# A change to a kernel

A Trainium2 kernel in raw Bass. Each change is traced through the code before it is run; then its result is given, and at the end why.

## The inputs

From the reference program:

~~~python
kernel_name = 'mk_audio_tower_d1_tok_aud1d512_r4_067c72'
~~~

The reference program's inputs, by name, type and shape:

~~~text
x: float32 [32, 40000]
L0_ffn_Wq: float32 [512, 128]
L0_ffn_bq: float32 [512]
L0_ffn_ln_g: float32 [64]
L0_ffn_ln_b: float32 [64]
L0_ffn_keys0: float32 [64, 32]
L0_ffn_keys1: float32 [64, 32]
L0_ffn_expert_down: float32 [4096, 128]
L0_ffn_expert_up: float32 [4096, 128]
~~~

## The kernel

This version passes the check below. Parts that the changes do not touch are left out, as marked.

~~~python
from contextlib import ExitStack
import numpy as np
import concourse.bass as bass
from concourse import mybir
F32 = mybir.dt.float32
BF16 = mybir.dt.bfloat16
U32 = mybir.dt.uint32
ALU = mybir.AluOpType
ACT = mybir.ActivationFunctionType
AX = mybir.AxisListType
D = 128
B, LEN = 32, 40000
NF = LEN // D + 1
TAIL = LEN - (NF - 1) * D
PAIRS = B // 2
PT = 2 * NF
NT = 5
START = [0, 128, 256, 384, PT - 128]
NTILES = PAIRS * NT
CH = [(0, 128), (128, 128), (256, NF - 256)]
H, QD, HALF, KEYS, TOP = 8, 64, 32, 64, 16
CAND = [(0, 1, 16, 0), (1, 1, 8, 16), (2, 2, 5, 24), (4, 4, 3, 34), (8, 8, 1, 46)]
NC = 54
NC8 = 38
FOLD = [(slice(34, 38), 0, 12), (slice(38, 42), 0, 8), (slice(42, 46), 0, 4), (slice(50, 54), 0, 4),
        (slice(46, 50), 1, 4), (slice(32, 34), 1, 12)]
NX, NY = 32, 4
NS = 4
NG, NQ = 4, 32
PICKED = -1000.0
SHIFT = 64.0
BASE = 768.0
RING = [0, 1, 0, 1, 2]
F_USES = [
    ["xT0", "hc0", "xnT0", "S00", "S02", "S11", "O0", "hT0", "P00", "P02", "VT0", "P10", "P12", "VT1", "ST1"],
    ["xT1", "hc1", "xnT1", "S01", "S10", "S12", "O1", "hT1", "P01", "P03", "P11", "P13", "VAR", "ST0"],
]
READ = {"VAR": ("stat_full", 1, 1), "ST0": ("stdT_full", 2, 1), "ST1": ("stdT_full", 2, 2)}
for _b in range(2):
    READ[f"xT{_b}"] = ("xT_copied", 2, _b + 1)
    READ[f"hc{_b}"] = ("hcs_full", 2, _b + 1)
    READ[f"xnT{_b}"] = ("xnT_copied", 2, _b + 1)
    READ[f"O{_b}"] = ("h2c_full", 2, _b + 1)
    READ[f"VT{_b}"] = ("vt_full", 2, _b + 1)
    READ[f"hT{_b}"] = ("hidTn_full", 2, _b + 1)
    for _c in range(3):
        READ[f"S{_b}{_c}"] = ("e_full", 6, 3 * _b + _c + 1)
    for _c in range(4):
        READ[f"P{_b}{_c}"] = ("sq_full", 8, 4 * _b + _c + 1)
def ring_use(k, t):
    return 2 * k + t // 2 if t < NT - 1 else k
def after(eng, sem, value):
    if isinstance(value, int) and value <= 0:
        return
    eng.wait_ge(sem, value)
def exists(k, t, lag):
    return not isinstance(k, int) or 0 <= NT * k + t - lag < NTILES
def build(nc, x, Wq, bq, ln_g, ln_b, keys0, keys1, down, up, ident_d, dct_d, indc_d, sel_d, row8_d, sel3_d, out):
    h2_dram = nc.dram_tensor("h2_scratch", [B * NF, D], F32).ap()
    out_rows = out.rearrange("b f d -> (b f) d")
    ctx = ExitStack()
    with ctx:
        def sb(name, shape, dt=F32):
            return ctx.enter_context(nc.sbuf_tensor(name, shape, dt))
        def pb(name, shape):
            return ctx.enter_context(nc.psum_tensor(name, shape, F32))
        def sem(name):
            return ctx.enter_context(nc.semaphore(name))
        ident = sb("ident", [128, 128])
# ... lines 70 to 81 left out
        WK = sb("WK", [128, 1024])
        bKs = sb("bKs", [81, 1024], BF16)
        WB = indc[:, 4, 24:40]
        Bc2 = sb("Bc2", [128, 16])
        C2 = sb("C2", [128, 2])
        gcol = sb("gcol", [128, 1])
        gsq = sb("gsq", [128, 1])
        bqc = sb("bqc", [128, 4])
        wmean = sb("wmean", [128, H])
        bmean = sb("bmean", [128, H])
        kin = sb("kin", [64, 2, HALF])
        ksq = sb("ksq", [64, 2, HALF])
        kss = sb("kss", [64, 2])
        kxh = sb("kxh", [64, 2])
        ky = sb("ky", [64, 2])
        ka = sb("ka", [64, 2])
        KB = sb("KB", [128, 256])
        DT = sb("DT", [128, 128])
        upR = sb("upR", [128, NY, D])
        xin = sb("xin", [128, 2, 3, D])
        xT = sb("xT", [128, PT])
        hcs = sb("hcs", [128, 2, 3, D + 1])
        xns = sb("xns", [128, 2, 3, D + 1])
        xnT = xT
        E = sb("E", [128, 2, 3, NF])
        h2c = sb("h2c", [128, 2, 3, D])
        h2n = sb("h2n", [128, 2, 3, D])
        hid = sb("hid", [128, 2, 3, D])
        hidTn = sb("hidTn", [128, PT])
        hidT = sb("hidT", [128, NT, 128])
        sq = sb("sq", [128, 4, PT])
        statT = sb("statT", [40, PT])
        rden = sb("rden", [128, 6])
        ss = [sb(f"ss{i}", [128, 6]) for i in (1, 2)]
        sv = [sb(f"sv{i}", [128, 6]) for i in (1, 2)]
        sxh = [sb(f"sxh{i}", [128, 6]) for i in (1, 2)]
        sy = [sb(f"sy{i}", [128, 6]) for i in (1, 2)]
        sa = sb("sa", [128, 40])
        v3 = sb("v3", [128, 40])
        xh3 = sb("xh3", [128, 40])
        y3 = sb("y3", [128, 40])
        std = sb("std", [128, 40])
        sdr = sb("sdr", [128, 40])
        one = sb("one", [128, 40])
        stdin = sb("stdin", [128, NT, 3, 3, 9], BF16)
        stdT = sb("stdT", [81, NT, 128], BF16)
        nA = sb("nA", [128, 80])
        nB = sb("nB", [128, 80])
        nC = sb("nC", [128, 80])
        nw = sb("nw", [128, 80])
        n2 = sb("n2", [128, 80])
        xh4 = sb("xh4", [128, 80])
        na = sb("na", [128, 80])
# ... lines 135 to 159 left out
        alpha = sb("alpha", [128, 3, 2, 128, NQ], BF16)
        WD = sb("WD", [128, 3, 3 * NY, NQ])
        ws = sb("ws", [128, NY, NQ])
        GL = sb("GL", [128, NY, NT, NQ])
        G = sb("G", [128, NY, NQ])
# ... lines 165 to 174 left out
        row8 = spare[0:9, 2560:3072]
        bm1 = spare[0:9, 3072:3584]
        down_in = spare[:, 3584:3712]
        spare1 = alpha[:, 1, :, :, :].rearrange("p a m q -> p (a m q)").bitcast(F32)
        WgN = spare1[:, 0:512].rearrange("p (c d) -> p c d", c=4)
        BmT = spare1[:, 512:548].rearrange("p (c h) -> p c h", c=4)
        tmpb = spare1[:, 1024:1536]
        bkr = spare1[0:9, 1536:2560]
        sel3 = spare1[0:9, 2560:2803]
        WgT = spare1[:, 2880:3392]
        Bm = spare1[0:9, 3392:3904]
        gB = spare1[:, 3904:3968]
        bB = spare1[:, 3968:4032]
        spare2 = alpha[:, 2, :, :, :].rearrange("p a m q -> p (a m q)")
        bk = spare2[0:9, 0:3072].rearrange("p (j n) -> p j n", j=3)
        sel3b = spare2[0:9, 3072:3315].rearrange("p (j n) -> p j n", j=3)
        bsq = spare1[:, 2816:2880]
        SC = pb("SC", [128, 1024])
        U = pb("U", [128, 512])
        EB = pb("EB", [128, 512])
        STE = EB[:, 0:256]
        QB = [pb(f"QB{i}", [128, 512]) for i in range(2)]
        FO = QB[1][:, 384:512]
        FB = [pb(f"FB{i}", [128, 512]) for i in range(2)]
        names = """loaded head_loaded xin_zeroed zeroed wqT_full bmean_full wmean_full wcT_full bqc_in_full gbq_full bm_half bqT_full kss_part
            knewton kn_full kbT_full dT_full weights_ready x_full xT_copied ss1_full
            guess1 guess2 guess3 guess4 kguess newton1 xn_full xnT_copied e_full rden_full h2c_full ss2_full newton2 h2_full
            hid_full hidTn_full sq_full v3_full newton3 std_full stdT_full hidT_full
            inner_full gelu_full gl_full hcs_full scores_full sraw_full eb_full
            rn_steps halves_full vs_full cs_full idxf_full ci_full c2_full zexp_full m_full wexp_full zs_full
            rz_full wz_full y_full st_full w1_full rest1_full w2_full rest2_full w3_full his_full lo_full
            beta_full alpha_full bw_full quads_full wd_full ws_steps g_full gd_full fo_full fin_full
            top_chain cand_chain identb_full wgn_psum wgn_full wk_psum wk_full bk_steps bks_psum bks_full
            wb_steps stat_full vt_full std_steps nrm_steps n2_steps """.split()
        s = {n: sem(n) for n in names}
        h2_stored = [sem(f"h2_stored{b}") for b in range(2)]
        out_stored = [sem(f"out_stored{i}") for i in range(3)]
        res_full = [sem(f"res_full{i}") for i in range(3)]
        f_full = [sem("f0_full"), sem("f1_full")]
        def f_use(name):
            bank = 0 if name in F_USES[0] else 1
            return bank, F_USES[bank].index(name)
        def f_claim(eng, name, j):
            b, i = f_use(name)
            what, per, at = READ[F_USES[b][i - 1]]
            after(eng, s[what], per * (j if i else j - 1) + at)
            return FB[b]
        def f_wait(eng, name, j):
            b, i = f_use(name)
            eng.wait_ge(f_full[b], len(F_USES[b]) * j + i + 1)
            return FB[b]
        def drive(eng, slot, front, late):
            for t in range(-1, NT):
# ... lines 228 to 235 left out
            def pair(k, fronts):
                for t in range(NT):
                    for p in range(4):
                        slot(k, t, p)
                        if fronts > 0:
                            front(k + 1, t, p)
                        if fronts > 1 and t == NT - 1 and p >= 2:
                            front(k + 2, -1, p)
# ... lines 244 to 250 left out
        def _(sp):
# ... lines 252 to 279 left out
            def front(j, t, p):
                if (t, p) == (2, 0):
                    if not isinstance(j, int) or j + 1 < PAIRS:
                        load_x(j + 1)
                if (t, p) in ((2, 1), (2, 2)):
                    b = p - 1
                    row = (2 * j + b) * NF
                    sp.wait_ge(s["h2_full"], 2 * j + b + 1)
                    sp.dma_start(h2_dram[bass.ds(row, 256), :].rearrange("(c p) d -> p c d", c=2),
                                 h2n[:, b, 0:2, :]).then_inc(h2_stored[b], 16)
                    sp.dma_start(h2_dram[bass.ds(row + 256, NF - 256), :],
                                 h2n[0:NF - 256, b, 2, :]).then_inc(h2_stored[b], 16)
# ... lines 292 to 312 left out
            drive(sp, slot, front, lambda t, p: None)
            for i, uses in enumerate((2 * PAIRS, 2 * PAIRS, PAIRS)):
                sp.wait_ge(out_stored[i], 16 * uses + 16)
        @block.tensor
        def _(pe):
            mm = nc.tensor.matmul
            def transposes(name, j, src, rows_done):
                b = int(name[-1])
                bank = f_claim(pe, name, j)
                rows_done()
                for c, (st, n) in enumerate(CH):
                    last = nc.tensor.transpose(bank[:, st:st + n], src[0:n, b, c, 0:D], ident[0:n, 0:n])
                last.then_inc(f_full[f_use(name)[0]], 1)
            def front(j, t, p):
# ... lines 327 to 331 left out
                if (t, p) == (-1, 3):
                    for b in range(2):
                        bank = f_claim(pe, f"hc{b}", j)
                        pe.wait_ge(s["xT_copied"], 2 * j + b + 1)
                        for c, (st, n) in enumerate(CH):
                            last = mm(bank[0:n, 129 * c:129 * c + 129], xT[:, NF * b + st:NF * b + st + n], dct[:],
                                      start=True, stop=True)
                        last.then_inc(f_full[b], 1)
                if (t, p) == (0, 3):
                    for b in range(2):
                        transposes(f"xnT{b}", j, xns, lambda: pe.wait_ge(s["xn_full"], 2 * j + b + 1))
                if (t, p) in ((0, 3), (1, 0)):
                    b = t
                    for c, (st, n) in enumerate(CH):
                        name = f"S{b}{c}"
                        bank = f_claim(pe, name, j)
                        pe.wait_ge(s["xnT_copied"], 2 * j + b + 1)
                        mm(bank[0:n, 0:NF], xnT[:, NF * b + st:NF * b + st + n], xnT[:, NF * b:NF * b + NF],
                           start=True, stop=True).then_inc(f_full[f_use(name)[0]], 1)
                if (t, p) == (1, 1):
                    for b in range(2):
                        bank = f_claim(pe, f"O{b}", j)
                        pe.wait_ge(s["e_full"], 6 * j + 3 * b + 3)
                        for c, (si, ni) in enumerate(CH):
                            for cj, (sj, nj) in enumerate(CH):
                                last = mm(bank[0:ni, 129 * c:129 * c + 129], E[0:nj, b, cj, si:si + ni],
                                          xns[0:nj, b, cj, :], start=(cj == 0), stop=(cj == 2))
# ... lines 359 to 394 left out
            def inner(k):
                pe.wait_ge(s["sraw_full"], NT * k + NT)
                for y in range(NY):
                    at = 160 * y if y < 3 else 512
                    for g in range(NG):
                        w = DT[:, y:128:NY]
                        last = mm(SC[32 * g:32 * g + 32, at:at + 160], w, hidT[:, :, NQ * g:NQ * g + NQ], start=True, stop=True)
                last.then_inc(s["inner_full"], 1)
            def scores(k1, t1):
                pe.wait_ge(s["hidT_full"], k1 + 1)
                pe.wait_ge(s["stdT_full"], 2 * k1 + 2)
                after(pe, s["sraw_full"], NT * k1 + t1)
                after(pe, s["gelu_full"], k1)
                for half in range(2):
                    cols = slice(512 * half, 512 * half + 512)
                    mm(SC[:, cols], hidT[:, t1, :], WK[:, cols], start=True, stop=False)
                    last = mm(SC[:, cols], stdT[:, t1, :], bKs[:, cols], start=False, stop=True)
                last.then_inc(s["scores_full"], 1)
            def rows(src, eye, dst, end):
                for a in range(2):
                    last = mm(dst[:, 128 * a:128 * a + 128], src[:, 16 * a:16 * a + 16, :].rearrange("p c h -> p (c h)"),
                              eye[:], start=(a == 0), stop=False, skip_group_check=True)
                for i, (cells, a, row) in enumerate(FOLD):
                    w = H * (cells.stop - cells.start)
                    last = mm(dst[8 * row:8 * row + w, 128 * a:128 * a + 128],
                              src[:, cells, :].rearrange("p c h -> p (c h)"), eye[:], start=False,
                              stop=(end and i == len(FOLD) - 1), skip_group_check=True)
                return last
            def less(buf, i):
                return mm(U[:, 0:256], minusb[:], wp[:, buf, i, :], start=False, stop=(i == 1), skip_group_check=True)
# ... lines 425 to 463 left out
            def late(t, p):
# ... lines 465 to 470 left out
                if (t, p) == (1, 2):
# ... lines 472 to 478 left out
                    last.then_inc(s["kbT_full"], 1)
                    pe.wait_ge(s["weights_ready"], 5)
                if (t, p) == (1, 3):
                    for c in range(4):
# ... lines 483 to 507 left out
        def _(act):
            A = nc.scalar.activation
            def setup():
                act.wait_ge(s["kbT_full"], 1)
                A(KB[:], SC[:, 0:256], ACT.Copy).then_inc(s["weights_ready"], 1)
                act.wait_ge(s["dT_full"], 1)
                A(DT[:], QB[0][:, 0:128], ACT.Copy).then_inc(s["weights_ready"], 1)
                act.wait_ge(s["bqT_full"], 1)
                A(bqc[:], QB[1][:, 0:4], ACT.Copy).then_inc(s["weights_ready"], 1)
                A(identb[:], ident[:], ACT.Copy).then_inc(s["identb_full"], 1)
                A(minusb[:], ident[:], ACT.Copy, scale=-1.0).then_inc(s["identb_full"], 1)
                act.wait_ge(s["weights_ready"], 5)
                act.wait_ge(s["zeroed"], 2)
                A(sel3b[:].rearrange("p j n -> p (j n)"), sel3[:], ACT.Copy).then_inc(s["identb_full"], 1)
            def guess(p, x_, scale, bias, sem_, value):
                A(p, x_, ACT.Ln, scale=scale, bias=bias).then_inc(sem_, 1)
                act.wait_ge(sem_, value)
                A(p, p, ACT.Exp, scale=-0.5).then_inc(sem_, 1)
            def row_guess(i, j):
                sem_ = s["guess1"] if i == 0 else s["guess2"]
                act.wait_ge(s["ss1_full"] if i == 0 else s["ss2_full"], 2 * j + 2)
                guess(sxh[i][:], ss[i][:], (2.0 * D) ** (2.0 / 3.0) / D, cmin[:, 1:2], sem_, 3 * j + 1)
                A(sv[i][:], ss[i][:], ACT.Identity, bias=cmin[:, 0:1]).then_inc(sem_, 1)
            def squares(dst, src, over, b, done):
                for c, (st, n) in enumerate(CH):
                    last = A(over[0:n, b, c, 0:D], src(c, n), ACT.Square, accum_out=dst[0:n, 3 * b + c:3 * b + c + 1])
                last.then_inc(done, 1)
                return last
            def front(j, t, p):
                if (t, p) == (-1, 3):
                    if j == 0:
                        act.wait_ge(s["zeroed"], 2)
                    for b in range(2):
                        bank = f_wait(act, f"xT{b}", j)
                        A(xT[:, NF * b:NF * b + NF], bank[:, 0:NF], ACT.Copy).then_inc(s["xT_copied"], 1)
                if (t, p) == (0, 0):
                    for b in range(2):
                        bank = f_wait(act, f"hc{b}", j)
                        squares(ss[0], lambda c, n: bank[0:n, 129 * c:129 * c + D], xns, b, s["ss1_full"])
                    row_guess(0, j)
                    for b in range(2):
                        bank = f_wait(act, f"hc{b}", j)
                        after(act, s["h2c_full"], 2 * j + b - 1)
                        A(hcs[:, b, 0:2, :], bank[:, 0:258].rearrange("p (c d) -> p c d", c=2), ACT.Copy)
                        n = CH[2][1]
                        A(hcs[0:n, b, 2, :], bank[0:n, 258:387], ACT.Copy).then_inc(s["hcs_full"], 1)
                if (t, p) == (0, 2):
                    act.wait_ge(s["newton1"], 4 * j + 4)
                    act.wait_ge(s["hcs_full"], 2 * j + 2)
                    for b in range(2):
                        for c, (st, n) in enumerate(CH):
                            last = A(xns[0:n, b, c, 0:D], hcs[0:n, b, c, 0:D], ACT.Copy,
                                     scale=sy[0][0:n, 3 * b + c:3 * b + c + 1])
                        last.then_inc(s["xn_full"], 1)
                if (t, p) == (0, 3):
                    for b in range(2):
                        bank = f_wait(act, f"xnT{b}", j)
                        A(xnT[:, NF * b:NF * b + NF], bank[:, 0:NF], ACT.Copy).then_inc(s["xnT_copied"], 1)
                if (t, p) in ((0, 3), (1, 0)):
                    b = t
                    after(act, s["gl_full"], j - 1)
                    for c, (st, n) in enumerate(CH):
                        name = f"S{b}{c}"
                        bank = f_wait(act, name, j)
                        A(E[0:n, b, c, :], bank[0:n, 0:NF], ACT.Exp, bias=cneg64[0:n, :]).then_inc(s["e_full"], 1)
                if (t, p) == (2, 0):
                    for b in range(2):
                        act.wait_ge(s["h2c_full"], 2 * j + b + 1)
                        squares(ss[1], lambda c, n: h2c[0:n, b, c, :], hid, b, s["ss2_full"])
                    row_guess(1, j)
                    for b in range(2):
                        after(act, h2_stored[b], 32 * j)
                        for c, (st, n) in enumerate(CH):
                            last = A(h2n[0:n, b, c, :], h2c[0:n, b, c, :], ACT.Identity, bias=hcs[0:n, b, c, D:D + 1])
                        last.then_inc(s["h2_full"], 1)
                if (t, p) == (2, 1):
                    act.wait_ge(s["newton2"], 4 * j + 4)
                    for b in range(2):
                        for c, (st, n) in enumerate(CH):
                            last = A(hid[0:n, b, c, :], h2c[0:n, b, c, :], ACT.Copy,
                                     scale=sy[1][0:n, 3 * b + c:3 * b + c + 1])
                        last.then_inc(s["hid_full"], 1)
                if (t, p) == (2, 2):
                    for b in range(2):
                        bank = f_wait(act, f"hT{b}", j)
                        A(hidTn[:, NF * b:NF * b + NF], bank[:, 0:NF], ACT.Copy).then_inc(s["hidTn_full"], 1)
                if (t, p) in ((2, 2), (3, 0)):
                    b = t - 2
                    for c in range(4):
                        bank = f_wait(act, f"P{b}{c}", j)
                        A(sq[:, c, NF * b:NF * b + NF], bank[:, 0:NF], ACT.Square, bias=bqc[:, c:c + 1]
                          ).then_inc(s["sq_full"], 1)
                if (t, p) in ((2, 3), (3, 1)):
                    b = t - 2
                    bank = f_wait(act, f"VT{b}", j)
                    after(act, s["stat_full"], j)
                    A(statT[:, NF * b:NF * b + NF], bank[0:40, 0:NF], ACT.Copy).then_inc(s["vt_full"], 1)
                if (t, p) == (3, 3):
                    act.wait_ge(s["v3_full"], j + 1)
                    guess(xh3[:], v3[:], 2.0 ** (2.0 / 3.0), 0.0, s["guess3"], 2 * j + 1)
                if (t, p) == (4, 0):
                    act.wait_ge(s["hidTn_full"], 2 * j + 2)
                    A(hidT[:, 0:4, :].rearrange("p t c -> p (t c)"), hidTn[:, 0:512], ACT.Copy)
                    A(hidT[:, 4, :], hidTn[:, START[4]:PT], ACT.Copy).then_inc(s["hidT_full"], 1)
                if (t, p) == (4, 0):
                    bank = f_wait(act, "ST0", j)
                    A(stdT[:, 0:4, :], bank[0:81, :].rearrange("p (t c) -> p t c", t=4), ACT.Copy).then_inc(s["stdT_full"], 1)
                    bank = f_wait(act, "ST1", j)
                    A(stdT[:, 4, :], bank[0:81, 0:128], ACT.Copy).then_inc(s["stdT_full"], 1)
            def slot(k, t, p):
                n = NT * k + t
                if p == 0 and exists(k, t, 2):
# ... lines 620 to 623 left out
                    after(act, s["y_full"], n - 2)
                    A(m[:], c2[:], ACT.Relu, scale=-1.0, bias=cpick[:]).then_inc(s["m_full"], 1)
                    after(act, s["wz_full"], n - 2)
                    A(wexp[:], cs[:, buf, :, :], ACT.Exp).then_inc(s["wexp_full"], 1)
                if p == 0 and exists(k, t, 3):
                    buf = RING[(t - 3) % NT]
                    act.wait_ge(s["st_full"], n - 2)
                    after(act, s["bw_full"], n - 4)
                    A(wp[:, buf, 0, :], U[:, 0:256], ACT.Copy).then_inc(s["w1_full"], 1)
                if p == 1 and exists(k, t, 5):
                    act.wait_ge(s["g_full"], n - 4)
                    for g in range(NG):
                        r = slice(32 * g, 32 * g + 32)
                        last = A(Gd[r, :, 32 * g:32 * g + 32], G[r, :, :], ACT.Copy)
                    last.then_inc(s["gd_full"], 1)
                if p == 0 and exists(k, t, 1):
# ... lines 640 to 653 left out
                if p == 3 and t == 0 and exists(k, 0, 0):
                    act.wait_ge(s["n2_steps"], 2 * k + 2)
                    guess(xh4[:], n2[:], 2.0 ** (2.0 / 3.0), 0.0, s["guess4"], 2 * k + 1)
                if p == 3 and t == NT - 1 and exists(k, 0, 0):
                    act.wait_ge(s["gelu_full"], k + 1)
                    after(act, s["g_full"], NT * k)
                    A(GL[:].rearrange("p y t q -> p (y t q)"), GLn, ACT.Copy).then_inc(s["gl_full"], 1)
                if p == 1 and exists(k, t, -1):
                    buf = RING[(t + 1) % NT]
                    act.wait_ge(s["scores_full"], n + 2)
                    after(act, s["halves_full"], n)
                    A(sraw[:, buf, :], SC[:], ACT.Copy).then_inc(s["sraw_full"], 1)
                if p == 1 and exists(k, t, 3):
                    act.wait_ge(s["rest1_full"], n - 2)
                    A(wp[:, RING[(t - 3) % NT], 1, :], U[:, 0:256], ACT.Copy).then_inc(s["w2_full"], 1)
                if p == 2 and exists(k, t, 3):
                    act.wait_ge(s["rest2_full"], n - 2)
                    A(wp[:, RING[(t - 3) % NT], 2, :], U[:, 0:256], ACT.Copy).then_inc(s["w3_full"], 1)
                if exists(k, t, 4):
                    act.wait_ge(s["quads_full"], 4 * (n - 4) + p + 1)
                if p == 3 and exists(k, t, 5):
                    buf = RING[t]
                    act.wait_ge(s["fo_full"], n - 4)
                    act.wait_ge(out_stored[buf], 16 * ring_use(k - 1, t) + 16)
                    A(ofin[:, buf, :], FO, ACT.Copy).then_inc(s["fin_full"], 1)
                if exists(k, t, 4):
                    if p == 0:
                        after(act, s["ws_steps"], 2 * (n - 5))
                    blocks = QB[p % 2][:, 0:384].rearrange("p (u s g) -> p s u g", u=8, g=NG)
                    for g in range(NG):
                        r = slice(32 * g, 32 * g + 32)
                        last = A(WD[r, RING[(t - 4) % NT], :, 8 * p:8 * p + 8], blocks[r, :, :, g], ACT.Copy)
                    last.then_inc(s["wd_full"], 1)
            def late(t, p):
                if (t, p) == (0, 3):
                    act.wait_ge(s["kss_part"], 3)
                    guess(kxh[:], kss[:], 2.0 ** (2.0 / 3.0), 0.0, s["kguess"], 1)
                if (t, p) == (1, 3):
                    setup()
                if (t, p) == (2, 0):
                    act.wait_ge(s["wgn_psum"], 1)
                    A(WgN[:].rearrange("p c d -> p (c d)"), U[:], ACT.Copy)
                    A(BmT[:].rearrange("p c h -> p (c h)"), EB[:, 0:36], ACT.Copy).then_inc(s["wgn_full"], 1)
                if (t, p) == (2, 1):
                    act.wait_ge(s["wk_psum"], 1)
                    A(WK[:], SC[:], ACT.Copy).then_inc(s["wk_full"], 1)
                if (t, p) == (3, 1):
                    act.wait_ge(s["bks_psum"], 1)
                    A(bKs[:], SC[0:81, :], ACT.Copy).then_inc(s["bks_full"], 1)
            drive(act, slot, front, late)
        @block.gpsimd
        def _(pool):
            tt = nc.gpsimd.tensor_tensor
            def step(out_, x_, p, a, lead, sem_, base):
                tt(a, p, p, ALU.mult).then_inc(sem_, 1)
                pool.wait_ge(sem_, base + 1)
                tt(a, a, x_, ALU.mult).then_inc(sem_, 1)
                pool.wait_ge(sem_, base + 2)
                tt(a, lead, a, ALU.subtract).then_inc(sem_, 1)
                pool.wait_ge(sem_, base + 3)
                tt(out_, p, a, ALU.mult).then_inc(sem_, 1)
            def setup():
                nc.gpsimd.memset(xin[:], 0.0).then_inc(s["xin_zeroed"], 1)
                nc.gpsimd.memset(ss[0][:], 1.0)
                nc.gpsimd.memset(ss[1][:], 1.0)
                nc.gpsimd.memset(clead[:], 1.5 * 2.0 ** (1.0 / 3.0))
                nc.gpsimd.memset(crow[:], 1.5 * (2.0 * D) ** (1.0 / 3.0))
                nc.gpsimd.memset(cmin[:, 0:1], D * 1e-5)
                nc.gpsimd.memset(cmin[:, 1:2], 1e-5 * (2.0 * D) ** (2.0 / 3.0))
                nc.gpsimd.memset(one[:], 1.0)
                nc.gpsimd.memset(kp[:], 0.0).then_inc(s["zeroed"], 1)
                nc.gpsimd.memset(xns[:], 1.0)
                nc.gpsimd.memset(stdin[:], 0.0)
                nc.gpsimd.memset(Gd[:], 0.0)
                nc.gpsimd.memset(cneg64[:], -SHIFT)
                nc.gpsimd.memset(cpick[:], PICKED + 1.0)
                for c in range(NS):
                    nc.gpsimd.memset(cdig[:, c:c + 1], BASE - float(NY * NX // NS * c))
                nc.gpsimd.memset(cquart[:], -0.75).then_inc(s["zeroed"], 1)
                pool.wait_ge(s["zeroed"], 2)
                nc.gpsimd.memset(stdin[:, :, 0, :, 8:9], 1.0)
            def late(t, p):
                if (t, p) == (0, 3):
                    pool.wait_ge(s["kss_part"], 3)
                    pool.wait_ge(s["kguess"], 2)
                    step(ky[:], kss[:], kxh[:], ka[:], clead[0:64, 0:2], s["knewton"], 0)
            def front(j, t, p):
                if (t, p) == (0, 2):
                    pool.wait_ge(s["guess1"], 3 * j + 3)
                    step(sy[0][:], sv[0][:], sxh[0][:], sa[:, 0:6], crow[:], s["newton1"], 4 * j)
                if (t, p) == (2, 0):
                    pool.wait_ge(s["guess2"], 3 * j + 3)
                    step(sy[1][:], sv[1][:], sxh[1][:], sa[:, 0:6], crow[:], s["newton2"], 4 * j)
                if (t, p) == (3, 3):
                    pool.wait_ge(s["v3_full"], j + 1)
                    pool.wait_ge(s["guess3"], 2 * j + 2)
                    step(y3[:], v3[:], xh3[:], sa[:], clead[:, 0:40], s["newton3"], 4 * j)
                    pool.wait_ge(s["newton3"], 4 * j + 4)
                    tt(std[:], v3[:], y3[:], ALU.mult).then_inc(s["std_steps"], 1)
                    def parts(i):
                        return stdin[:, :, i, :, 0:H]
                    def thrice(a):
                        return a.rearrange("p (t h) -> p t h", t=NT).unsqueeze(2).to_broadcast([128, NT, 3, H])
                    by_tile = "p (t h) -> p t h"
                    pool.wait_ge(s["std_steps"], 5 * j + 1)
                    tt(parts(0), thrice(std[:]), thrice(one[:]), ALU.mult).then_inc(s["std_steps"], 1)
                    pool.wait_ge(s["std_steps"], 5 * j + 2)
                    tt(sdr[:].rearrange(by_tile, t=NT), std[:].rearrange(by_tile, t=NT), parts(0)[:, :, 0, :],
                       ALU.subtract).then_inc(s["std_steps"], 1)
                    pool.wait_ge(s["std_steps"], 5 * j + 3)
                    tt(parts(1), thrice(sdr[:]), thrice(one[:]), ALU.mult).then_inc(s["std_steps"], 1)
                    pool.wait_ge(s["std_steps"], 5 * j + 4)
                    tt(sdr[:].rearrange(by_tile, t=NT), sdr[:].rearrange(by_tile, t=NT), parts(1)[:, :, 0, :],
                       ALU.subtract).then_inc(s["std_steps"], 1)
                    pool.wait_ge(s["std_steps"], 5 * j + 5)
                    tt(parts(2), thrice(sdr[:]), thrice(one[:]), ALU.mult).then_inc(s["std_full"], 1)
            def half_norms(j):
                def halves(a):
                    return a.rearrange("p (n a) -> p n a", a=2)
                def both(a):
                    return a.unsqueeze(2).to_broadcast([128, 40, 2])
# ... lines 775 to 778 left out
                pool.wait_ge(s["nrm_steps"], 4 * j + 2)
                tt(nw[:], nA[:], nC[:], ALU.add).then_inc(s["nrm_steps"], 1)
                pool.wait_ge(s["nrm_steps"], 4 * j + 3)
                tt(n2[:], nw[:], nB[:], ALU.add).then_inc(s["nrm_steps"], 1)
            def cells(dst, v, done):
                halves = v.rearrange("p (h a) r -> p h a r", a=2)
                for i0, ni, nj, off in CAND:
                    by = "p (j i) h -> p h i j" if i0 == 4 else "p (i j) h -> p h i j"
                    o = dst[:, off:off + ni * nj, :].rearrange(by, i=ni)
                    a0 = halves[:, :, 0, i0:i0 + ni].unsqueeze(3).to_broadcast([128, H, ni, nj])
                    a1 = halves[:, :, 1, 0:nj].unsqueeze(2).to_broadcast([128, H, ni, nj])
                    last = tt(o, a0, a1, ALU.add)
                last.then_inc(done, 1)
            def slot(k, t, p):
                n = NT * k + t
                if p == 0 and exists(k, t, 5):
                    pool.wait_ge(s["wd_full"], 4 * (n - 4))
                    wd = WD[:, RING[t], :, :]
                    tt(ws[:], wd[:, 0:NY, :], wd[:, NY:2 * NY, :], ALU.add).then_inc(s["ws_steps"], 1)
                    pool.wait_ge(s["ws_steps"], 2 * (n - 5) + 1)
                    tt(ws[:], ws[:], wd[:, 2 * NY:3 * NY, :], ALU.add).then_inc(s["ws_steps"], 1)
                    pool.wait_ge(s["ws_steps"], 2 * (n - 5) + 2)
                    pool.wait_ge(s["gl_full"], k)
                    tt(G[:], ws[:], GL[:, :, t, :], ALU.mult).then_inc(s["g_full"], 1)
                if p == 0 and t == 1 and exists(k, t, 0):
                    pool.wait_ge(s["n2_steps"], 2 * k + 2)
                    pool.wait_ge(s["guess4"], 2 * k + 2)
                    step(rn[:], n2[:], xh4[:], na[:], clead[:], s["rn_steps"], 4 * k)
                if p == 0 and exists(k, t, 1):
# ... lines 808 to 846 left out
        def _(dve):
            V = nc.vector
            def heads(ap, n=QD):
                return ap.rearrange("p (h q) -> p h q", q=n)
            def setup():
                dve.wait_ge(s["loaded"], 16 * 17)
                dve.wait_ge(s["zeroed"], 1)
                V.tensor_tensor(ksq[:], kin[:], kin[:], ALU.mult).then_inc(s["kss_part"], 1)
                dve.wait_ge(s["kss_part"], 1)
                V.tensor_reduce(kss[:], ksq[:], AX.X, ALU.add).then_inc(s["kss_part"], 1)
                dve.wait_ge(s["kss_part"], 2)
                V.tensor_scalar(kss[:], kss[:], 1e-24, None, ALU.max).then_inc(s["kss_part"], 1)
                V.tensor_reduce(bmean[:], heads(bqB[:]), AX.X, ALU.add).then_inc(s["bmean_full"], 1)
                dve.wait_ge(s["bmean_full"], 1)
                V.tensor_scalar(bmean[:], bmean[:], 1.0 / QD, None, ALU.mult).then_inc(s["bmean_full"], 1)
                dve.wait_ge(s["bmean_full"], 2)
                V.tensor_tensor(heads(bqB[:]), heads(bqB[:]), bmean[:].unsqueeze(2).to_broadcast([128, H, QD]),
                                ALU.subtract).then_inc(s["bqc_in_full"], 1)
                dve.wait_ge(s["bqc_in_full"], 1)
                V.tensor_tensor(heads(gbq[:]), heads(bqB[:]), gB[:].unsqueeze(1).to_broadcast([128, H, QD]),
                                ALU.mult).then_inc(s["gbq_full"], 1)
                V.tensor_tensor(heads(bm1[:]), heads(sel[:]), bB[0:9, :].unsqueeze(1).to_broadcast([9, H, QD]),
                                ALU.mult)
                dve.wait_ge(s["gbq_full"], 1)
                V.tensor_tensor(Bm[:], row8[:], gbq[0:9, :], ALU.mult).then_inc(s["bm_half"], 1)
                dve.wait_ge(s["bm_half"], 1)
                V.tensor_tensor(Bm[:], Bm[:], bm1[:], ALU.add).then_inc(s["weights_ready"], 1)
                dve.wait_ge(s["wqT_full"], 1)
                V.tensor_reduce(wmean[:], heads(U[:]), AX.X, ALU.add).then_inc(s["wmean_full"], 1)
                dve.wait_ge(s["wmean_full"], 1)
                V.tensor_scalar(wmean[:], wmean[:], 1.0 / QD, None, ALU.mult).then_inc(s["wmean_full"], 1)
                dve.wait_ge(s["wmean_full"], 2)
                V.tensor_tensor(heads(WcT[:]), heads(U[:]), wmean[:].unsqueeze(2).to_broadcast([128, H, QD]),
                                ALU.subtract).then_inc(s["wcT_full"], 1)
                dve.wait_ge(s["wcT_full"], 1)
                V.tensor_tensor(heads(WgT[:]), heads(WcT[:]), gB[:].unsqueeze(1).to_broadcast([128, H, QD]),
                                ALU.mult).then_inc(s["weights_ready"], 1)
                dve.wait_ge(s["knewton"], 4)
                for i in range(4):
                    V.tensor_scalar(kp[:, i, 32 * i:32 * i + 32], kin[:, i % 2, :], ky[:, i % 2:i % 2 + 1], None,
                                    ALU.mult).then_inc(s["kn_full"], 1)
            def front(j, t, p):
                if (t, p) == (1, 3):
                    for b in range(2):
                        bank = f_wait(dve, f"O{b}", j)
                        dve.wait_ge(s["hcs_full"], 2 * j + b + 1)
                        V.reciprocal(rden[:, 3 * b:3 * b + 2], bank[:, 128:258:129])
                        n = CH[2][1]
                        V.reciprocal(rden[0:n, 3 * b + 2:3 * b + 3], bank[0:n, 386:387]).then_inc(s["rden_full"], 1)
                        dve.wait_ge(s["rden_full"], 2 * j + b + 1)
                        for c, (st, n) in enumerate(CH):
                            last = V.scalar_tensor_tensor(out=h2c[0:n, b, c, :], in0=bank[0:n, 129 * c:129 * c + D],
                                                          scalar=rden[0:n, 3 * b + c:3 * b + c + 1], in1=hcs[0:n, b, c, 0:D],
                                                          op0=ALU.mult, op1=ALU.add)
                        last.then_inc(s["h2c_full"], 1)
                if (t, p) == (3, 3):
                    bank = f_wait(dve, "VAR", j)
                    stat = bank[:, 0:40 * NT].rearrange("p (t n) -> p t n", t=NT)
                    V.tensor_scalar(v3[:].rearrange("p (t h) -> p t h", t=NT), stat[:, :, 0:H], 1e-5, None, ALU.add
                                    ).then_inc(s["v3_full"], 1)
                    V.tensor_copy(nA[:].rearrange("p (t n) -> p t n", t=NT), stat[:, :, 8:24])
                    V.tensor_tensor(nB[:].rearrange("p (t n) -> p t n", t=NT), stat[:, :, 24:40],
                                    Bc2[:].unsqueeze(1).to_broadcast([128, NT, 16]), ALU.add).then_inc(s["stat_full"], 1)
            def norms(j):
                dve.wait_ge(s["nrm_steps"], 4 * j + 4)
                after(dve, s["rn_steps"], 4 * j)
                V.scalar_tensor_tensor(out=n2[:], in0=nw[:], scalar=1e-7, in1=n2[:], op0=ALU.mult, op1=ALU.max
                                       ).then_inc(s["n2_steps"], 1)
                dve.wait_ge(s["n2_steps"], 2 * j + 1)
                V.scalar_tensor_tensor(out=n2[:].rearrange("p (n a) -> p n a", a=2),
                                       in0=v3[:].unsqueeze(2).to_broadcast([128, 40, 2]), scalar=1e-24,
                                       in1=n2[:].rearrange("p (n a) -> p n a", a=2), op0=ALU.mult, op1=ALU.max
                                       ).then_inc(s["n2_steps"], 1)
            def digits(k, t):
                n = NT * k + t
                if exists(k, t, 3):
                    old = RING[(t - 3) % NT]
                    dve.wait_ge(s["his_full"], n - 2)
                    after(dve, s["beta_full"], n - 3)
                    V.scalar_tensor_tensor(out=lo[:], in0=STE, scalar=BASE, in1=hi[:, 0, :], op0=ALU.add, op1=ALU.subtract
                                           ).then_inc(s["lo_full"], 1)
                    after(dve, s["quads_full"], 4 * (n - 4))
# ... lines 929 to 938 left out
            def slot(k, t, p):
# ... lines 940 to 969 left out
                if p == 1:
                    sums = exists(k, t, 2)
                    if sums:
                        dve.wait_ge(s["cand_chain"], 31)
                        dve.sem_clear(s["cand_chain"])
                        dve.wait_ge(s["zexp_full"], n - 1)
                        V.tensor_reduce(zs[:], zexp[:], AX.X, ALU.add).then_inc(s["zs_full"], 1)
                    if sums:
                        dve.wait_ge(s["zs_full"], n - 1)
                        after(dve, s["wz_full"], n - 2)
                        V.reciprocal(rz[:], zs[:]).then_inc(s["rz_full"], 1)
                if p == 3:
                    if exists(k, t, 1):
                        buf = RING[(t - 1) % NT]
                        dve.wait_ge(s["cs_full"], n)
                        after(dve, s["wexp_full"], n - 1)
                        chain = s["cand_chain"]
                        for h in range(H):
                            V.max(top[:, h, 0:8], cs[:, buf, h, 0:NC8]).then_inc(chain, 1)
                        for h in range(H):
                            dve.wait_ge(chain, h + 1)
                            V.match_replace(crest[:, h, :], top[:, h, 0:8], cs[:, buf, h, :], PICKED).then_inc(chain, 1)
                        for h in range(H):
                            dve.wait_ge(chain, H + h + 1)
                            V.max(top[:, h, 8:16], crest[:, h, :]).then_inc(chain, 1)
                        for h in range(H):
                            dve.wait_ge(chain, 2 * H + h + 1)
                            V.match_replace(c2[:, :, h], top[:, h, 8:16], crest[:, h, :], PICKED
                                            ).then_inc(chain if h < H - 1 else s["c2_full"], 1)
                    if exists(k, t, 0):
                        dve.wait_ge(s["top_chain"], 79)
                        dve.sem_clear(s["top_chain"])
            def late(t, p):
                if (t, p) == (0, 1):
                    setup()
                if (t, p) == (2, 1):
                    step = s["wb_steps"]
                    V.tensor_tensor(heads(tmpb[:]), heads(WgT[:]), bB[:].unsqueeze(1).to_broadcast([128, H, QD]), ALU.mult
                                    ).then_inc(step, 1)
                    dve.wait_ge(step, 1)
                    V.tensor_reduce(WB, heads(tmpb[:], HALF), AX.X, ALU.add).then_inc(step, 1)
                    dve.wait_ge(step, 2)
                    V.tensor_scalar(WB, WB, 2.0, None, ALU.mult).then_inc(step, 1)
                    V.tensor_tensor(heads(tmpb[:]), heads(gbq[:]), bB[:].unsqueeze(1).to_broadcast([128, H, QD]), ALU.mult
                                    ).then_inc(step, 1)
                    dve.wait_ge(step, 4)
                    V.tensor_reduce(Bc2[:], heads(tmpb[:], HALF), AX.X, ALU.add).then_inc(step, 1)
                    dve.wait_ge(step, 5)
                    V.tensor_scalar(Bc2[:], Bc2[:], 2.0, None, ALU.mult)
                    V.tensor_tensor(bsq[:], bB[:], bB[:], ALU.mult).then_inc(step, 1)
                    dve.wait_ge(step, 6)
                    V.tensor_reduce(C2[:], heads(bsq[:], HALF), AX.X, ALU.add).then_inc(step, 1)
                    V.tensor_tensor(gsq[:], gcol[:], gcol[:], ALU.mult).then_inc(step, 1)
                    dve.wait_ge(step, 8)
                    V.tensor_scalar(indc[:, 0:4, 8:24], indc[:, 0:4, 8:24], gsq[:], None, ALU.mult).then_inc(step, 1)
                if (t, p) == (2, 2):
                    step = s["bk_steps"]
                    dve.wait_ge(s["wk_psum"], 1)
                    for half in range(2):
                        cols = slice(512 * half, 512 * half + 512)
                        src = QB[half][0:9, :]
                        V.tensor_copy(bk[:, 0, cols], src).then_inc(step, 1)
                        dve.wait_ge(step, 4 * half + 1)
                        V.tensor_tensor(bkr[:, cols], src, bk[:, 0, cols], ALU.subtract).then_inc(step, 1)
# ... lines 1034 to 1038 left out
def constants():
    kk = np.arange(D)[:, None].astype(np.float64)
    tt = np.arange(D)[None, :].astype(np.float64)
    basis = np.cos(np.pi * (2.0 * tt + 1.0) * kk / (2.0 * D))
    scale = np.full((D, 1), np.sqrt(2.0 / D))
    scale[0, 0] = np.sqrt(1.0 / D)
    basis = (scale * basis).astype(np.float32).astype(np.float64)
    mean = basis.mean(axis=0, keepdims=True)
    dct = np.concatenate([(basis - mean).T, mean.T], axis=1).astype(np.float32)
# ... lines 1048 to 1063 left out
_INS = ["x", "L0_ffn_Wq", "L0_ffn_bq", "L0_ffn_ln_g", "L0_ffn_ln_b", "L0_ffn_keys0", "L0_ffn_keys1",
        "L0_ffn_expert_down", "L0_ffn_expert_up"]
def kernel(**inputs):
# ... lines 1067 to 1070 left out
    for name, a in [(n, inputs[n]) for n in _INS] + list(constants().items()):
        a = np.ascontiguousarray(a)
        arrays[f"in_{name}"] = a
        args.append(nc.dram_tensor(f"in_{name}", a.shape, mybir.dt.from_np(a.dtype), kind="ExternalInput").ap())
    out = nc.dram_tensor("out_0", (B, NF, D), F32, kind="ExternalOutput").ap()
# ... lines 1076 to 1079 left out
~~~

## The check

Each version is built for the chip and then run in the instruction-level simulator with its race detector on. The run must end, and the outputs must be finite and agree with the reference within bounds. A version can fail by a data race, a semaphore race, a deadlock, NaN or inf, wrong values, a read of memory that it has not written, or a refusal by the build. The simulator fills memory that was never written with NaN and refuses most reads of bytes that still belong to an earlier tile. The race detector takes semaphore waits and drains, with what follows from them, as order. Queue order serves between TensorE's matmuls and transposes, except in the row-tile case below; on another engine it does not order a compute instruction's write after an earlier compute instruction's read, whatever the distance. It also counts as data races, when nothing orders them, two engines on one PSUM bank and 32-partition quadrant, reads included; two matmuls from different row tiles of one tiling mode into one bank and quadrant; and two Pool instructions in which different Q7 cores both read or both write the same 16 partitions, the cores being counted from each operand's start partition. A wait on an engine's compute instruction covers its earlier compute instructions. Most reads of SBUF or PSUM bytes last written under another tensor's name are refused, padding included.

## Change 1, to the kernel above

~~~diff
--- before.py
+++ after.py
@@ -40,7 +40,7 @@
     READ[f"xT{_b}"] = ("xT_copied", 2, _b + 1)
     READ[f"hc{_b}"] = ("hcs_full", 2, _b + 1)
     READ[f"xnT{_b}"] = ("xnT_copied", 2, _b + 1)
-    READ[f"O{_b}"] = ("h2c_full", 2, _b + 1)
+    READ[f"O{_b}"] = ("osc_full", 2, _b + 1)
     READ[f"VT{_b}"] = ("vt_full", 2, _b + 1)
     READ[f"hT{_b}"] = ("hidTn_full", 2, _b + 1)
     for _c in range(3):
@@ -105,6 +105,7 @@
         xnT = xT
         E = sb("E", [128, 2, 3, NF])
         h2c = sb("h2c", [128, 2, 3, D])
+        osc = sb("osc", [128, 2, 3, D])
         h2n = sb("h2n", [128, 2, 3, D])
         hid = sb("hid", [128, 2, 3, D])
         hidTn = sb("hidTn", [128, PT])
@@ -198,7 +199,7 @@
         FB = [pb(f"FB{i}", [128, 512]) for i in range(2)]
         names = """loaded head_loaded xin_zeroed zeroed wqT_full bmean_full wmean_full wcT_full bqc_in_full gbq_full bm_half bqT_full kss_part
             knewton kn_full kbT_full dT_full weights_ready x_full xT_copied ss1_full
-            guess1 guess2 guess3 guess4 kguess newton1 xn_full xnT_copied e_full rden_full h2c_full ss2_full newton2 h2_full
+            guess1 guess2 guess3 guess4 kguess newton1 xn_full xnT_copied e_full rden_full osc_full h2c_full ss2_full newton2 h2_full
             hid_full hidTn_full sq_full v3_full newton3 std_full stdT_full hidT_full
             inner_full gelu_full gl_full hcs_full scores_full sraw_full eb_full
             rn_steps halves_full vs_full cs_full idxf_full ci_full c2_full zexp_full m_full wexp_full zs_full
@@ -570,6 +571,15 @@
                         name = f"S{b}{c}"
                         bank = f_wait(act, name, j)
                         A(E[0:n, b, c, :], bank[0:n, 0:NF], ACT.Exp, bias=cneg64[0:n, :]).then_inc(s["e_full"], 1)
+                if (t, p) == (1, 3):
+                    for b in range(2):
+                        bank = f_wait(act, f"O{b}", j)
+                        act.wait_ge(s["rden_full"], 2 * j + b + 1)
+                        after(act, s["h2_full"], 2 * j + b - 1)
+                        for c, (st, n) in enumerate(CH):
+                            last = A(osc[0:n, b, c, :], bank[0:n, 129 * c:129 * c + D], ACT.Copy,
+                                     scale=rden[0:n, 3 * b + c:3 * b + c + 1])
+                        last.then_inc(s["osc_full"], 1)
                 if (t, p) == (2, 0):
                     for b in range(2):
                         act.wait_ge(s["h2c_full"], 2 * j + b + 1)
@@ -741,6 +751,13 @@
                 if (t, p) == (0, 2):
                     pool.wait_ge(s["guess1"], 3 * j + 3)
                     step(sy[0][:], sv[0][:], sxh[0][:], sa[:, 0:6], crow[:], s["newton1"], 4 * j)
+                if (t, p) == (1, 3):
+                    for b in range(2):
+                        pool.wait_ge(s["osc_full"], 2 * j + b + 1)
+                        pool.wait_ge(s["hcs_full"], 2 * j + b + 1)
+                        tt(h2c[:, b, 0:2, :], osc[:, b, 0:2, :], hcs[:, b, 0:2, 0:D], ALU.add)
+                        n = CH[2][1]
+                        tt(h2c[0:n, b, 2, :], osc[0:n, b, 2, :], hcs[0:n, b, 2, 0:D], ALU.add).then_inc(s["h2c_full"], 1)
                 if (t, p) == (2, 0):
                     pool.wait_ge(s["guess2"], 3 * j + 3)
                     step(sy[1][:], sv[1][:], sxh[1][:], sa[:, 0:6], crow[:], s["newton2"], 4 * j)
@@ -889,16 +906,10 @@
                 if (t, p) == (1, 3):
                     for b in range(2):
                         bank = f_wait(dve, f"O{b}", j)
-                        dve.wait_ge(s["hcs_full"], 2 * j + b + 1)
+                        after(dve, s["h2c_full"], 2 * j + b - 1)
                         V.reciprocal(rden[:, 3 * b:3 * b + 2], bank[:, 128:258:129])
                         n = CH[2][1]
                         V.reciprocal(rden[0:n, 3 * b + 2:3 * b + 3], bank[0:n, 386:387]).then_inc(s["rden_full"], 1)
-                        dve.wait_ge(s["rden_full"], 2 * j + b + 1)
-                        for c, (st, n) in enumerate(CH):
-                            last = V.scalar_tensor_tensor(out=h2c[0:n, b, c, :], in0=bank[0:n, 129 * c:129 * c + D],
-                                                          scalar=rden[0:n, 3 * b + c:3 * b + c + 1], in1=hcs[0:n, b, c, 0:D],
-                                                          op0=ALU.mult, op1=ALU.add)
-                        last.then_inc(s["h2c_full"], 1)
                 if (t, p) == (3, 3):
                     bank = f_wait(dve, "VAR", j)
                     stat = bank[:, 0:40 * NT].rearrange("p (t n) -> p t n", t=NT)
@@ -1004,6 +1015,7 @@
                     setup()
                 if (t, p) == (2, 1):
                     step = s["wb_steps"]
+                    dve.wait_ge(s["weights_ready"], 5)
                     V.tensor_tensor(heads(tmpb[:]), heads(WgT[:]), bB[:].unsqueeze(1).to_broadcast([128, H, QD]), ALU.mult
                                     ).then_inc(step, 1)
                     dve.wait_ge(step, 1)
~~~

### Trace

1. The hunks in order.
 - `READ["O{b}"]` moves from `h2c_full` to `osc_full`, which changes what the next claim of FB[b] after O waits for.
 - New SBUF tensor `osc`, [128, 2, 3, 128] fp32.
 - New semaphore `osc_full`.
 - ACT front (1,3): reads FB[b] and `rden`, writes `osc`, increments `osc_full`.
 - Pool front (1,3): `h2c = osc + hcs`, increments `h2c_full`.
 - DVE front (1,3): keeps both reciprocals. It loses the waits on `hcs_full` and `rden_full` and the three scalar_tensor_tensor writes, and gains a wait on `h2c_full` at 2j+b-1.
 - DVE late (2,1): new wait `weights_ready` ≥ 5.

2. Shapes and legality. NF = 40000//128+1 = 313, so CH is 128, 128, 57. ACT reads `bank[0:n, 129*c:129*c+D]`, at most column 386 of 512, one bank. A per-partition `scale=` on a Copy is the form already used for `xns`. ScalarE may read PSUM. Both Pool operands are SBUF, so the ban on GpSimd in PSUM is not touched. `hcs[:, b, 0:2, 0:D]` and `osc[:, b, 0:2, :]` are both [128, 2, 128].

3. Are all bytes written before they are read? `osc` chunks 0 and 1 are written on 128 partitions, chunk 2 on 0:57, and Pool reads exactly those. `rden` columns 3b and 3b+1 are written on 128 partitions and column 3b+2 on 57; ACT reads `rden[0:n, ...]` with the same n. `h2c` is again written on the same rows that ACT's `squares` reads. No unwritten byte is read.

4. Values. Before: bank·rden + hcs. After: Copy with scale rden, then ALU.add in fp32. The formula is the same apart from rounding.

5. PSUM: can DVE and ACT be in FB[b] together? ACT does `act.wait_ge(s["rden_full"], 2*j+b+1)` before its read, and the increment is on the second reciprocal, which covers the first. While ACT reads FB[0], DVE may read FB[1], another bank. DVE's next printed FB read is VAR, after later PE uses. Separate in time or bank.

6. May PE overwrite FB[b] too early? In F_USES, O0 is followed by hT0 in bank 0 and O1 by hT1 in bank 1. The claim waits `osc_full` ≥ 2j+b+1. That increment is on the last ACT read, and ACT had waited for `rden_full`, so DVE's reads are covered as well. For j=0: 1 and 2; for j=7: 15 and 16; for j=15: 31 and 32, out of 32 increments. `f_full` is only waited on by the extra reader, so its counts stay put.

7. `rden` reuse. DVE (j=1, b=0) waits `h2c_full` ≥ 1 and (1,1) waits ≥ 2; j=0 gives -1 and 0, both skipped by `after`. Pool's increment 2(j-1)+b+1 = 2j+b-1 follows `osc_full` of (j-1,b), which follows ACT's read of `rden`. It also follows `rden_full` of that use, so the write over DVE's own older write is ordered.

8. `osc` reuse. ACT (j,b) overwrites what Pool read for (j-1,b). ACT waits `h2_full` ≥ 2j+b-1, its own increment after `act.wait_ge(s["h2c_full"], ...)` at (2,0) of j-1, whose largest value is 2j. So Pool's adds of j-1 are finished, and ACT's own earlier `osc` writes are behind the same chain.

9. `h2c` reuse. The readers of j-1 are ACT: squares, h2n at (2,0), `hid` at (2,1). Pool's write for j follows `osc_full` ≥ 2j+b+1, an ACT instruction later than all of these, and a wait covers the earlier ones. Pool's own previous write is covered through ACT's wait on `h2c_full`.

10. `hcs` reuse. Its reader for `h2c` is now Pool rather than DVE. ACT's rewrite waits `after(act, s["h2c_full"], 2*j+b-1)`: for j=1, b=0 that is 1, Pool's chunk-2 add, with the chunk 0:2 add earlier on Pool. Does that add, on 57 partitions, cover the wider one? The check takes a wait on an engine's compute instruction as covering its earlier compute instructions, so it does.

11. Pool cores. Every operand of both adds starts at partition 0, so each group of 16 partitions belongs to the same core as in the neighbouring steps (`step`, `cells`). The Trainium skill warns that consecutive Pool instructions are no barrier between cores; here the two adds touch different columns, and the next printed front work, newton2, uses other tensors.

12. What did DVE's removed wait on its own `rden_full` supply? It completed all earlier DVE work. In the prologue, late (2,1) reads `WgT` and `gbq`, which DVE wrote in `setup` at (0,1). The skill says the DRAIN does not make a same-engine read safe. The new `weights_ready` ≥ 5 needs all five increments (three ACT, two DVE). The WgT write carries the last DVE one, and `gbq` is earlier in the queue, so both are ordered.

13. Could that wait hang? ACT's three increments are in `setup` at late (1,3), needing `kbT_full`, `dT_full`, `bqT_full` from PE. PE issues these ahead of its own wait for `weights_ready` ≥ 5 at late (1,2), and DVE's two increments are in `setup` at (0,1), before (2,1) in its queue, so likely none of the five depends on (2,1). If ACT's front (1,3) comes before its late (1,3), it needs only PE's O at (1,1) and DVE's reciprocals. The order inside `drive` is left out.

14. Other steady uses of the removed self-wait. It came once per pair. `v3` is read by DVE in `norms(k)` and rewritten at (3,3): norms → `n2_steps` → Pool's rn step → Pool's later work, which DVE waits for through `cs_full`, provided the cells follow rn in Pool's queue (partly left out). `nA`/`nB` are reread only by Pool, and DVE waits `nrm_steps` in `norms`. The last norms write of `n2` is followed by Pool's rewrite through the `rn_steps` path. The removed `hcs_full` wait guarded the `hcs` read that left DVE too.

15. Is there a cycle in the steady state? At (1,3): DVE slot, then reciprocals; ACT slot, then `osc`; Pool slot, then adds; ACT (2,0) front waits `h2c_full`. The chain runs PE → DVE → ACT → Pool → ACT. One cycle would be DVE, before its front (1,3), needing ACT or Pool work placed after theirs. The printed DVE waits at slot (1,3), `cs_full` n and `wexp_full` n-1, with n = 5k+1, concern items n-1 and n-2; the wexp one is produced at p=0 of the same t. ACT's own slot (1,3) waits `quads_full` and `fo_full`, PE work on items n-4 and n-5. The DVE wait on `h2c_full` of j-1 is a whole pair old. The Pool line for `cs_full` and PE's quads are left out; printed lines close no cycle.

16. Space. `osc` adds 3072 bytes per partition. The listing leaves out tensor declarations, so the total cannot be formed. `xnT = xT` and the `spare` views over `alpha` hint at thrift, but show no overflow. One more semaphore stays under the 256 on the core, of which some are reserved.

17. Weighing. No certain fault appears. The riskiest access is ACT's read of FB[b] beside DVE's reciprocals, closed by the `rden_full` wait, with PE held off by the `osc_full` claim. What remains is unseen space and unseen slot order. The forecast is a pass.

Verdict before the run: it passes the check (chance of passing: 80 in 100).

### Result

The version passed the check. It also gave the right result on a Trainium2 chip.

## Why change 1 passed

A near version failed with a data race:

~~~text
RaceCondition: Single-core race (core 0)
READ(alpha) without proper synchronization with prior op WRITE(alpha) which is DVE instruction #14, but this READ is only synchronized with DVE instructions through #13.
Prior Instruction I-22741 : DVE TensorTensor wait:S[wcT_full]>=1 out=[dt.float32@alpha_set+6976:[[12288, 128], [1, 512]]] in=[dt.float32@WcT_set:[[512, 128], [1, 512]], dt.float32@alpha_set+8000:[[12288, 128], [0, 8], [1, 64]]] op=AluOpType.mult  update:S[weights_ready]++1
[cut]
~~~

From that version to this one:

~~~diff
--- before.py
+++ after.py
@@ -1016,4 +1016,5 @@
                 if (t, p) == (2, 1):
                     step = s["wb_steps"]
+                    dve.wait_ge(s["weights_ready"], 5)
                     V.tensor_tensor(heads(tmpb[:]), heads(WgT[:]), bB[:].unsqueeze(1).to_broadcast([128, H, QD]), ALU.mult
                                     ).then_inc(step, 1)
~~~

The easiest place to break was the prologue, not the new ACT and Pool path. In `setup`, DVE writes `WgT`, a view of `alpha`, and increments `weights_ready`. At late (2,1) DVE reads it back in the product into `tmpb`. The rule, from the Trainium skill and the message, is that DVE queue order does not make a read after a write safe.

Before the change, `dve.wait_ge(s["rden_full"], 2 * j + b + 1)` in front (1,3) likely covered this write: the wait on DVE's own later increment also completed the earlier instructions. The change removes it. The replacement `after(dve, s["h2c_full"], 2 * j + b - 1)` is skipped at j = 0.

The near version's message names the write as DVE #14, the TensorTensor that waits `wcT_full` and updates `weights_ready`. The read is ordered only through #13. The message does not print the reader; likely it is the `tmpb` product, the line just below the one added.

`dve.wait_ge(s["weights_ready"], 5)` needs all five increments: three from ACT, and `Bm` and `WgT` from DVE. So #14 is complete first, and `gbq` with it. In the new path, ACT's `rden_full` wait and the `osc_full` claim keep DVE, ACT and PE apart on FB.

The trace in hindsight. The forecast was right, and step 12 decided it: it saw that the removed self-wait had been completing the `setup` writes, and that `weights_ready` ≥ 5 replaces it. Step 14 is false in "It came once per pair": the wait stood inside `for b in range(2)`, so it came twice per pair. Its conclusion is unaffected. Step 15's list of waits at slot (1,3) is incomplete: in the printed code DVE also waits on `cand_chain` and `top_chain` there, and ACT on `out_stored`. Steps 13, 14 and 15 rested partly on left-out lines (`drive`, `half_norms`, Pool and PE slots). The pass settles for this run the doubts over slot order and deadlock, and over space in step 16. Step 17 named ACT's FB read as the riskiest access; the near version shows that the `WgT` read was the one that broke without its line.

To carry over. When work moves off a DVE queue and takes with it a wait on DVE's own semaphore, list which earlier DVE writes that wait was completing, prologue writes included, and check that each later DVE read of them has another wait.
